# A change to a kernel

A Trainium2 kernel in Tile. Each change is traced through the code before it is run; then its result is given, and at the end why.

## The inputs

From the reference program:

~~~python
kernel_name = 'mk_xattn_ffn_d2_seqx_r8_df4a0a'
~~~

The reference program's inputs, by name, type and shape:

~~~text
x: float32 [64, 64, 128]
ctx_768: float32 [64, 64, 96]
mask_BxS_bf1: bool [64, 64]
mask_BxS2_bf1: bool [64, 64]
L0_xattn_Wq: float32 [128, 128]
L0_xattn_Wk: float32 [96, 128]
L0_xattn_Wv: float32 [96, 128]
L0_xattn_W_film_in: float32 [128, 256]
L0_xattn_b_film_in: float32 [256]
L0_xattn_W_film_out: float32 [128, 256]
L0_xattn_b_film_out: float32 [256]
L0_xattn_g_norm_in: float32 [128]
L0_xattn_b_norm_in: float32 [128]
L0_xattn_g_norm_out: float32 [128]
L0_xattn_b_norm_out: float32 [128]
L0_xattn_g_ffn: float32 [128]
L0_xattn_b_ffn: float32 [128]
L0_xattn_W1: float32 [128, 512]
L0_xattn_b1: float32 [512]
L0_xattn_W2: float32 [512, 128]
L0_xattn_b2: float32 [128]
L0_xattn_log_dt: float32 [128]
L0_xattn_A_re: float32 [128, 64]
L0_xattn_A_im: float32 [128, 64]
L0_xattn_C_re: float32 [128, 64]
L0_xattn_C_im: float32 [128, 64]
L0_xattn_D_skip: float32 [128]
L0_xattn_mod_gate: float32 []
L0_ffn_rw1: float32 [128, 512]
L0_ffn_rb1: float32 [512]
L0_ffn_rw2: float32 [512, 8]
L0_ffn_rb2: float32 [8]
L0_ffn_ew1: float32 [8, 128, 512]
L0_ffn_eb1: float32 [8, 512]
L0_ffn_ew2: float32 [8, 512, 128]
L0_ffn_eb2: float32 [8, 128]
L1_xattn_Wq: float32 [128, 128]
L1_xattn_bq: float32 [128]
L1_xattn_Wk: float32 [96, 128]
L1_xattn_bk: float32 [128]
L1_xattn_Wv: float32 [96, 128]
L1_xattn_bv: float32 [128]
L1_xattn_Wo: float32 [128, 128]
L1_xattn_bo: float32 [128]
L1_xattn_scale: float32 [1]
L1_ffn_Wg: float32 [8, 128]
L1_ffn_W1: float32 [8, 256, 128]
L1_ffn_b1: float32 [8, 256]
L1_ffn_A1: float32 [8, 16, 128]
L1_ffn_B1: float32 [8, 256, 16]
L1_ffn_W2: float32 [8, 128, 256]
L1_ffn_b2: float32 [8, 128]
L1_ffn_A2: float32 [8, 16, 256]
L1_ffn_B2: float32 [8, 128, 16]
L1_ffn_W3: float32 [8, 256, 128]
L1_ffn_b3: float32 [8, 256]
L1_ffn_A3: float32 [8, 16, 128]
L1_ffn_B3: float32 [8, 256, 16]
~~~

## The kernel

This version passes the check below. Parts that the changes do not touch are left out, as marked.

~~~python
import math
from contextlib import ExitStack
import numpy as np
import concourse.bass as bass
import concourse.tile as tile
from concourse import mybir
from concourse._compat import with_exitstack
from concourse.masks import make_identity
F32 = mybir.dt.float32
I32 = mybir.dt.int32
BF16 = mybir.dt.bfloat16
U32 = mybir.dt.uint32
# ... lines 13 to 16 left out
PSUM = bass.MemoryType.PSUM
DRAM = bass.MemoryType.DRAM
P = 128
NT = 32
NG = 8
GT = 4
EPS = 1e-5
TAKEN = -(2.0**127)
MASKED = -1.0e30
E8 = 8
CAP = 512
# ... lines 28 to 34 stand in the diff
TB = 40
LEAD = 8
PV = {}
_at = 0
for _n, _w in (
    ("log_dt", 1), ("D_skip", 1), ("g_ffn", 1), ("b_ffn", 1), ("b1", 4), ("rb1", 4),
# ... lines 41 to 48 left out
for _n, _w in (
    ("mod_gate", 1), ("scale", 1), ("rb2", 8), ("g_in", 128), ("b_in", 128), ("bf_in", 256), ("bf_out", 256),
    ("b2", 128), ("bo", 128), ("g_out", 128), ("b_out", 128),
# ... lines 52 to 56 left out
WV = {}
_at = 0
for _n, _w in (
    ("WF", 512), ("W1", 512), ("W2", 512), ("rw1", 512), ("rw2", 32), ("Wq1", 128), ("Wo1", 128), ("WgT", 8),
# ... lines 61 to 65 left out
def bc(ap, axis, n):
    a = ap.unsqueeze(axis)
    shape = list(a.shape)
    shape[axis] = n
    return a.to_broadcast(shape)
def run(tc, tasks):
    tasks = sorted((t if len(t) == 4 else (*t, 0) for t in tasks), key=lambda t: t[0])
    live = []
    step = tasks[0][0]
    end = object()
    base = tc.cur_priority - step * 1000
    while tasks or live:
        while tasks and tasks[0][0] <= step:
            live.append(tasks.pop(0))
        live.sort(key=lambda t: t[1])
        at = 0
        kept = []
        for t in live:
            tc.cur_priority = first = base + (step + t[3]) * 1000 + at
            if next(t[2], end) is not end:
                kept.append(t)
            at += tc.cur_priority - first
        live = kept
        step += 1
    tc.cur_priority = base + (step + 100) * 1000
def every(n, gen):
    for _ in gen:
        for _ in range(n):
            yield
@with_exitstack
def fused_kernel(ctx: ExitStack, tc: tile.TileContext, d, out):
    nc = tc.nc
    V, A, G, T = nc.vector, nc.scalar, nc.gpsimd, nc.tensor
    cst = ctx.enter_context(tc.tile_pool(name="cst", bufs=1))
    wk = ctx.enter_context(tc.tile_pool(name="wk", bufs=2))
# ... lines 101 to 118 stand in the diff
    ew = l1.enter_context(tc.tile_pool(name="ew", bufs=1, side="right"))
    ewt = ew.tile([P, 2, E8 * 512], F32, name="ewt")
    ew1 = ewt[:, 0, :].rearrange("p (e h) -> p e h", e=E8)
    ew2 = ewt[:, 1, :].rearrange("p (e c k) -> p e c k", e=E8, c=4)
    BT = ewt.rearrange("p a (d b l) -> p (a d) b l", b=2, l=64)
    eb2 = ew.tile([96, E8, P], BF16, name="eb2")
    x_v = d["x"].rearrange("(n p) c -> p n c", p=P)
    out_v = out.rearrange("(n p) c -> p n c", p=P)
    X = [cst.tile([P, GT, P], F32, tag=f"X{g}", name=f"X{g}") for g in range(NG)]
    def load(name, shape, src, eng=nc.sync):
        t = cst.tile(shape, F32, tag=name, name=name)
        eng.dma_start(t, src)
        return t
    nc.sync.dma_start(X[0], x_v[:, 0:GT, :])
# ... lines 133 to 135 left out
    vm8 = cst.tile([64, 64], U8, name="vm8")
    nc.scalar.dma_start(vm8, d["vmask"])
    tm8 = cst.tile([P, 64], U8, name="tm8")
    nc.scalar.dma_start(tm8, d["tmask"])
    cx0 = wa.tile([96, 512], F32, tag="cx", name="cx")
    nc.sync.dma_start(cx0, d["ctxT"][:, 0:512])
    pv = load("pv", [P, NPV], d["pv"])
    XC = [wa.tile([P, 32, 64], F32, tag="XC", name=f"XC{h}", bufs=2) for h in range(2)]
    rv = XC[0].rearrange("p b d -> p (b d)")[:, 0:NR0]
    nc.sync.dma_start(rv, d["rv"][:, 0:NR0].to_broadcast([P, NR0]))
    rvo = wa.tile([P, NRV - NR0], F32, name="rvo", bufs=1)
    nc.sync.dma_start(rvo, d["rv"][:, NR0:NRV].to_broadcast([P, NRV - NR0]))
    w128 = wa.tile([P, NW0], F32, tag="w128", name="w128", bufs=1)
    nc.sync.dma_start(w128, d["w128"][:, 0:NW0])
    w128b = load("w128b", [P, NW - NW0], d["w128"][:, NW0:NW])
    WF, W1, W2, rw1, rw2 = (w128[:, a : a + w] for a, w in list(WV.values())[0:5])
    Wq1, Wo1, WgT = (w128b[:, a - NW0 : a - NW0 + w] for a, w in list(WV.values())[5:8])
    W2 = W2.rearrange("p (c e) -> p c e", e=P)
    rw2 = rw2.rearrange("p (c e) -> p c e", e=E8)
    for g in range(1, NG):
        nc.sync.dma_start(X[g], x_v[:, GT * g : GT * g + GT, :])
    def col(name, i=0):
        a, _ = PV[name]
# ... lines 159 to 162 left out
    def row(name, parts=P):
        a, w = RV[name]
        return rv[0:parts, a : a + w] if a < NR0 else rvo[0:parts, a - NR0 : a - NR0 + w]
    ident = cst.tile([P, P], F32, name="ident")
# ... lines 167 to 171 left out
    def block_mask(name, width, n):
        m = cst.tile([P, n], F32, tag=name, name=name)
        G.affine_select(
            out=m, in_=ones[:, 0:n], compare_op=ALU.is_ge, fill=0.0, base=0,
            pattern=[[-width, n]], channel_multiplier=1,
        )
        G.affine_select(
            out=m, in_=m, compare_op=ALU.is_ge, fill=0.0, base=width - 1,
            pattern=[[width, n]], channel_multiplier=-1,
# ... lines 181 to 183 left out
    mr = cst.tile([P, 2], F32, name="mr")
    V.tensor_tensor(mr, m32[:, 0:4:2], m32[:, 1:4:2], ALU.add)
    mk = cst.tile([P, 2], F32, name="mk")
    V.tensor_tensor(mk, m32[:, 0:2], m32[:, 2:4], ALU.add)
    I2 = cst.tile([P, 64], F32, name="I2")
    V.tensor_tensor(I2, ident[:, 0:64], ident[:, 64:128], ALU.add)
    idb = cst.tile([64, 64], BF16, name="idb")
    V.tensor_copy(idb, ident[0:64, 0:64])
    vmb = cst.tile([64, 64], BF16, name="vmb")
    V.tensor_scalar(vmb, vm8, -1.0, -MASKED, ALU.add, ALU.mult)
    tm4 = cst.tile([P, 64], F32, name="tm4")
    V.tensor_copy(tm4, tm8)
    V.tensor_scalar(tm4, tm4, 0.25, None, ALU.mult)
    scale1 = cst.tile([P, 1], F32, name="scale1")
    V.tensor_copy(scale1, row("scale"))
    ones96 = cst.tile([96, P], BF16, name="ones96")
    G.memset(ones96, 1.0)
    def moments(src, mv=None):
        st = sm.tile([P, GT, 6], F32, tag="st", name="st")
        for j in range(GT):
            V.bn_stats(st[:, j, :], src[:, j, :])
        if mv is None:
            mv = sm.tile([P, GT, 2], F32, tag="mv", name="mv")
# ... lines 207 to 209 left out
    def rsqrt(dst, src, n):
        V.tensor_scalar(dst, src, EPS, None, ALU.add)
        G.tensor_tensor(dst, dst, mhalf[:, 0:n], ALU.pow)
    def ln_stats(src):
        mv = moments(src)
        r = sm.tile([P, 2, GT], F32, tag="rs", name="rs")
        rsqrt(r[:, 0, :], mv[:, :, 1], GT)
        yield
        V.scalar_tensor_tensor(r[:, 1, :], mv[:, :, 0], -1.0, r[:, 0, :], ALU.mult, ALU.mult)
        yield
        return r[:, 0, :], r[:, 1, :]
    def ln_apply(dst, src, rn):
        for j in range(GT):
# ... lines 223 to 235 stand in the diff
            A.copy(xT, t)
        return xT
    st1 = cst.tile([P, NG, GT, 2], F32, name="st1")
    rn1 = cst.tile([P, 3, NG, GT], F32, name="rn1")
    def first_stats(g0, g1):
        for g in range(g0, g1):
            moments(X[g], st1[:, g])
# ... lines 243 to 246 left out
        ve = sm.tile([P, 32], F32, tag="ve", name="ve")[:, 0:n]
# ... lines 248 to 251 left out
        G.tensor_tensor(r, ve, mhalf[:, 0:n], ALU.pow)
        G.tensor_tensor(r1, r1, mhalf[:, 0:n], ALU.pow)
# ... lines 254 to 256 left out
    tri = cst.tile([P, P], F32, name="tri")
    G.affine_select(
        out=tri, in_=ones, compare_op=ALU.is_gt, fill=0.0, base=0, pattern=[[1, P]], channel_multiplier=-1
    )
    m64 = block_mask("m64", 64, 2)
    m8 = block_mask("m8", 8, 16)
    mh = cst.tile([P, 4], F32, name="mh")
# ... lines 264 to 276 stand in the diff
    D1 = [dram.tile([E8 * REG + P, RW], F32, tag=f"D1{h}", name=f"D1{h}") for h in range(2)]
    Y1 = [dram.tile([NTOK, P], F32, tag=f"Y1{h}", name=f"Y1{h}") for h in range(2)]
    Y0_v = Y0.rearrange("(k n p) c -> p k n c", k=2, p=P)
    Y1_v = [y.rearrange("(k n p) c -> p k n c", k=2, p=P) for y in Y1]
    def blank():
        yield
        nc.sync.dma_start(disp.rearrange("(p a) c -> p a c", p=P), bc(empty, 1, NSLOT // P))
        for h in range(2):
            nc.sync.dma_start(D1[h][E8 * REG : E8 * REG + P, :], empty)
        yield
        nc.sync.dma_start(
            Y0.rearrange("(p a) c -> p a c", p=P), bc(empty[:, 0:P], 1, 2 * NTOK // P)
        )
    def split3(dst, src, tmp):
        G.memset(dst, 0.0)
        for i in range(3):
            V.tensor_copy(tmp, src)
            V.tensor_copy(dst[32 * i : 32 * i + 1], tmp[32 * i : 32 * i + 1])
            if i < 2:
                V.tensor_tensor(src, src, tmp, ALU.subtract)
    b5 = cst.tile([96, 6, P], BF16, name="b5")
    rb2 = cst.tile([96, E8], BF16, name="rb2")
    def film_weights():
        mg = row("mod_gate")
        V.tensor_scalar(WF, WF, mg, None, ALU.mult)
        t = [wk.tile([P, 512], F32, tag="h", name="setup", bufs=6) for _ in range(3)]
        wt = t[0][:, 256:384]
        V.tensor_tensor(wt, WF[:, 0:P], row("b_in"), ALU.mult)
        V.tensor_tensor(WF[:, P : 2 * P], WF[:, P : 2 * P], wt, ALU.add)
        V.tensor_tensor(WF[:, 0:P], WF[:, 0:P], row("g_in"), ALU.mult)
        br = [t[i][0:96].rearrange("p (i c) -> p i c", c=P) for i in range(2)]
        for i in range(4):
            V.tensor_scalar(
                br[1][:, i, :], (row("bf_in", 96), row("bf_out", 96))[i // 2][:, (i % 2) * P : (i % 2) * P + P],
                mg[0:96], 1.0 - i % 2, ALU.mult, ALU.add,
            )
        V.tensor_copy(br[0][:, 0, :], row("b2", 96))
        V.tensor_copy(br[0][:, 1, :], row("bo", 96))
        wt2 = br[0][:, 3, :]
        V.tensor_tensor(wt2, br[1][:, 0, :], row("b_in", 96), ALU.mult)
        V.tensor_tensor(br[1][:, 1, :], br[1][:, 1, :], wt2, ALU.add)
        V.tensor_tensor(br[1][:, 0, :], br[1][:, 0, :], row("g_in", 96), ALU.mult)
        yield
        tmp = t[2][0:96].bitcast(BF16)
        split3(b5[:, 0:4, :], br[1], tmp[:, 0:512].rearrange("p (i c) -> p i c", c=P))
        split3(b5[:, 4:6, :], br[0][:, 0:2, :], tmp[:, 512:768].rearrange("p (i c) -> p i c", c=P))
        yield
        rbs = br[0][:, 2, 0:E8]
        V.tensor_copy(rbs, row("rb2", 96))
        split3(rb2, rbs, tmp[:, 768 : 768 + E8])
    def s4d_kernel():
# ... lines 328 to 334 left out
        def tt(o, a, b, op, eng=G):
# ... lines 336 to 373 left out
        sn, sh = s("sn"), s("sh")
        A.activation(sn, th, AF.Sin)
        A.activation(sh, th, AF.Sin, scale=0.5)
# ... lines 377 to 399 left out
        tt(ta, ta, tb, ALU.subtract, V)
# ... lines 401 to 404 left out
        ta, tb = s("pa"), s("pb")
        def level(o, u, v, z0, z1, op, L):
            for i in range(0, L, 16):
                j = min(L, i + 16)
                tt(t1[:, i:j], v[:, i:j], bc(z1, 1, j - i), ALU.mult)
                if j - i > 8:
                    yield
                tt(o[:, L + i : L + j], u[:, i:j], bc(z0, 1, j - i), ALU.mult)
# ... lines 413 to 417 left out
        while L < 64:
            yield from level(Wr, Wr, Wi, zr, zi, ALU.subtract, L)
            if L < 32:
                yield from level(Wi, Wi, Wr, zr, zi, ALU.add, L)
# ... lines 422 to 424 left out
                tt(zr2, ta, tb, ALU.subtract)
# ... lines 426 to 431 left out
        G.memset(kp[:, 0:64], 0.0)
        V.tensor_reduce(kp[:, 64:128], Wr, AX.X, ALU.add)
        V.tensor_tensor(kp[:, 64:65], kp[:, 64:65], col("D_skip"), ALU.add)
        nc.sync.dma_start(kpad.rearrange("d (r i) -> d r i", r=16), bc(kp, 1, 16))
        for dh in range(2):
            G.memset(BT[64 * dh : 64 * dh + 64, :, 1 - dh, :], 0.0)
        yield
        for dh in range(2):
            base = kpad[64 * dh : 64 * dh + 64, :]
            for a in range(0, 64, 16):
                nc.sync.dma_start(
                    BT[64 * dh + a : 64 * dh + a + 16, :, dh, :],
                    bass.AP(
                        tensor=base.tensor, offset=base.offset + 64 - a, ap=[[P - 1, 16], [16 * P, 64], [1, 64]]
# ... lines 446 to 453 stand in the diff
            nc.sync.dma_start(ew1[:, e, :], d["ew1"][e])
            nc.sync.dma_start(ew2[:, e, :, :], d["ew2"][e].rearrange("(c p) k -> p c k", p=P))
        yield
    SC0 = 1.0 / float(np.sqrt(32).astype(np.float32))
    shared = [{} for _ in range(NG)]
    def prepare0(g):
        sh = shared[g]
        if g == 1:
            first_stats(2, NG)
        cx = wa.tile([96, 512], F32, tag="cx", name="cx") if g > 0 else cx0
        if g > 0:
# ... lines 465 to 486 stand in the diff
        for pp in range(2):
# ... lines 488 to 498 stand in the diff
    minus = wa.tile([P, 1], F32, name="minus", bufs=1)
    G.memset(minus, -1.0)
    am = [wa.tile([P, 2, 2, 64], F32, tag=f"am{i}", name=f"am{i}", bufs=1) for i in range(2)]
    for i in range(2):
        G.memset(am[i], 0.0)
    def attn0(g, pp):
        sh = shared[g]
        s_ps = ps()
# ... lines 507 to 514 stand in the diff
        mx = wa.tile([P, 8, 4, 8], F32, tag="mx", name="mx", bufs=3)
        rep = wa.tile([P, 8, 64], F32, tag="rep", name="rep", bufs=3)
        e = wa.tile([P, 8, 64], F32, tag="e", name="e", bufs=3)
        nmx = sm.tile([P, 8], F32, tag="nmx", name="nmx")
        for n in range(4):
            for r in range(8):
                cur = s if n == 0 else rep
                V.max(mx[:, r, n, :], cur[:, r, :])
                V.match_replace(rep[:, r, :], mx[:, r, n, :], cur[:, r, :], TAKEN)
                if r % 4 == 3:
                    if n == 0:
                        V.tensor_scalar(nmx[:, r - 3 : r + 1], mx[:, r - 3 : r + 1, 0, 0], -SC0, None, ALU.mult)
                        for i in range(4):
                            A.activation(
                                e[:, r - 3 + i, :], s[:, r - 3 + i, :], AF.Exp, bias=nmx[:, r - 3 + i : r - 2 + i],
# ... lines 530 to 532 left out
        den = sm.tile([P, 8], F32, tag="den", name="den")
        top = wa.tile([P, 32], F32, tag="top", name="top")
        for r in range(8):
            A.activation(
                top, mx[:, r].rearrange("p n k -> p (n k)"), AF.Exp, bias=nmx[:, r : r + 1], scale=SC0,
                accum_out=den[:, r : r + 1],
            )
        A.activation(rep, rep, AF.Relu, bias=minus, scale=2.0 / TAKEN)
        G.tensor_tensor(e, e, rep, ALU.mult)
        yield
        V.reciprocal(den, den)
        V.tensor_tensor(
            den.rearrange("p (b h) -> p b h", h=2), den.rearrange("p (b h) -> p b h", h=2),
            bc(tm4[:, 8 * g + 4 * pp : 8 * g + 4 * pp + 4], 2, 2), ALU.mult,
        )
        G.tensor_tensor(e, e, bc(den, 2, 64), ALU.mult)
        eh = e.rearrange("p (b h) k -> p b h k", h=2)
# ... lines 550 to 556 stand in the diff
                start=True, stop=True,
            )
        z = wa.tile([P, 2, P], F32, tag="z", name="z")
        for jj in range(2):
            A.activation(
                z[:, jj, :], X[g][:, 2 * pp + jj, :], AF.Copy, scale=rn1[:, 2, g, 2 * pp + jj : 2 * pp + jj + 1]
            )
        yield
        for b2 in range(2):
# ... lines 566 to 572 stand in the diff
                start=True, stop=True,
            )
# ... lines 575 to 581 stand in the diff
        V.tensor_tensor(xf, z, f[:, :, P : 2 * P], ALU.add)
        n0 = 8 * (g % 4) + 4 * pp
        for b2 in range(2):
            for dh in range(2):
                nc.sync.dma_start(
# ... lines 587 to 605 stand in the diff
                    start=True, stop=True,
                )
                if dd % 8 == 7:
                    yield
# ... lines 610 to 618 stand in the diff
                nc.sync.dma_start(
                    Y[64 * b2 : 64 * b2 + 64, :, 64 * dh : 64 * dh + 64],
                    XC[g // 4][64 * dh : 64 * dh + 64, n0 + b2 : n0 + 8 : 2, :],
                )
# ... lines 623 to 629 stand in the diff
            V.tensor_tensor(xp, yp, f[:, :, 0:P], ALU.mult)
# ... lines 631 to 682 stand in the diff
    def top2(lg):
        mx = sm.tile([P, GT, 8], F32, tag="mx8", name="mx8")
        ix = sm.tile([P, GT, 8], U32, tag="ix8", name="ix8")
        for j in range(GT):
            V.max(mx[:, j, :], lg[:, j, :])
            V.max_index(ix[:, j, :], mx[:, j, :], lg[:, j, :])
        ef = sm.tile([P, 2, GT], F32, tag="ef", name="ef")
        V.tensor_copy(ef, ix[:, :, 0:2].rearrange("p j k -> p k j"))
        oh = sm.tile([P, 2, GT, E8], F32, tag="oh", name="oh")
# ... lines 692 to 704 stand in the diff
        )
        yield
        po = sm.tile([P, 2, GT, E8], F32, tag="po", name="po")
        V.tensor_tensor(
            po, oh, bc(p_ps[:, 0 : GT * E8].rearrange("p (j e) -> p j e", e=E8), 1, 2), ALU.mult
        )
# ... lines 711 to 746 stand in the diff
        V.tensor_tensor(sidx[:, :, n0:n1], pos, pc, ALU.add)
# ... lines 748 to 762 stand in the diff
            tc.declare_no_dep(q.ins, o.ins, reason="the writes are to different rows")
        scattered[dst.name].append(q)
    tasks = [(0, 1, film_weights()), (0, 2, every(2, s4d_kernel()), 0), (2, 2, blank(), 0)]
    for g in range(NG):
        first = 16 * g
# ... lines 768 to 778 stand in the diff
    for n, k in (("t", 2), ("m", 4), ("s", 2)):
        banks[n] = ctx.enter_context(tc.tile_pool(name=f"l{n}", bufs=k, space=PSUM, reuse_waits="tile"))
    def pm():
        return banks["m"].tile([P, 512], F32, tag="m", name="pm")
    WE = lw.tile([P, E8, 516], F32, name="WE")
    W1e, W3e = WE[:, :, 0:256], WE[:, :, 256:512]
# ... lines 785 to 789 left out
    V.tensor_copy(WE[:, :, 514:516], cols("lb3").rearrange("p (e c) -> p e c", c=2))
    wf = ctx.enter_context(tc.tile_pool(name="wf", bufs=2, reuse_waits="tile"))
    we = l1.enter_context(tc.tile_pool(name="we", bufs=2, side="right", reuse_waits="tile"))
    def expert(e):
        dx = we.tile([P, 4, RW], F32, tag="dx", name="dx", bufs=4)
        nc.sync.dma_start(dx, disp[e * CAP : (e + 1) * CAP, :].rearrange("(s p) c -> p s c", p=P))
# ... lines 796 to 807 stand in the diff
        for c in range(4):
            h_ps = pm()
            T.matmul(h_ps, ew1[:, e, c * P : (c + 1) * P], dT, start=True, stop=True)
            yield
            hc = wk.tile([P, 512], F32, tag="h", name="hc", bufs=6)
            if c % 2:
                V.tensor_scalar(hc, h_ps, col("eb1", 4 * e + c), 0.0, ALU.add, ALU.max)
            else:
                A.activation(hc, h_ps, AF.Relu, bias=col("eb1", 4 * e + c))
            h.append(hc)
        yield
        o = pm()
        T.matmul(o, ones96, bc(eb2[:, e, :], 1, 4), start=True, stop=False)
        for c in range(4):
            for j in range(4):
                T.matmul(
                    o[:, j * P : (j + 1) * P], h[c][:, j * P : (j + 1) * P], ew2[:, e, c, :],
                    start=False, stop=(c == 3 and j == 3),
                )
        yield
        eo = wf.tile([P, 4, P], F32, tag="e1", name="eo", bufs=4)
# ... lines 829 to 835 stand in the diff
    km = lw.tile([P, 4], F32, name="km")
    V.tensor_scalar(km, mh, col("bk"), None, ALU.mult)
    vmk = lw.tile([P, 8, 2, 8], F32, name="vmk")
    for a in range(2):
        V.tensor_copy(vmk[:, :, a, :], m64[:, a : a + 1].unsqueeze(2).to_broadcast([P, 8, 8]))
    smk = lw.tile([P, 4, 2, 2], F32, name="smk")
    for a in range(2):
        V.tensor_copy(smk[:, :, a, :], m64[:, a : a + 1].unsqueeze(2).to_broadcast([P, 4, 2]))
    Vz = [lw.tile([P, 8, 16, 9], F32, tag=f"Vz{i}", name=f"Vz{i}") for i in range(2)]
    for i in range(2):
        V.tensor_copy(
            Vz[i][:, :, :, 8], bc(vmk[:, :, :, 0].rearrange("p a b -> p (a b)"), 1, 8)
        )
    def merge():
        for e in range(0, E8, 2):
            low = wf.tile([80, 2, 384], F32, tag="low", name="low", bufs=1)
            lo = {}
            for i, n in enumerate("132"):
# ... lines 854 to 870 left out
            for i in range(2):
                for c in range(2):
                    at = (2 * i + c) * P
                    T.matmul(
                        u[:, at : at + P], lo["A2"][:, i, c * P : (c + 1) * P], lo["B2"][:, i, :],
# ... lines 876 to 880 left out
    kept = [{} for _ in range(NG)]
    def keys1(g):
        sh = kept[g]
        cx = wf.tile([96, 8, 2, 64], F32, tag="cx1", name="cx1")
# ... lines 885 to 892 left out
        sh["Kz"] = Kz = wf.tile([P, 8, 4, 64], F32, tag="Kz", name="Kz")
# ... lines 894 to 912 left out
    def queries1(g):
        sh = kept[g]
# ... lines 915 to 919 left out
        rn = yield from ln_stats(X[g])
# ... lines 921 to 925 left out
        xT = evacuate(t)
        yield
        q = pm()
        T.matmul(q, Wq1, xT, start=True, stop=True)
        yield
        sh["Qz"] = Qz = wf.tile([P, 8, 4, 64], F32, tag="Qz", name="Qz")
# ... lines 932 to 937 left out
    def attn1(g, j):
        sh = kept[g]
# ... lines 940 to 957 left out
        for bb in range(2):
# ... lines 959 to 962 left out
            eT = wf.tile([P, 512], F32, tag="eT", name="eT")
# ... lines 964 to 973 left out
        rc = sm.tile([P, 2, 16], F32, tag="rc", name="rc")
        V.reciprocal(rc.rearrange("p b h -> p (b h)"), a9[:, :, 8])
        V.tensor_tensor(rc, rc, bc(smk.rearrange("p a b c -> p (a b c)"), 1, 2), ALU.mult)
        on = wf.tile([P, 2, P], F32, tag="on", name="on")
        V.tensor_tensor(
            on.rearrange("p b (h c) -> p (b h) c", c=8), a9[:, :, 0:8],
            bc(rc.rearrange("p b h -> p (b h)"), 2, 8), ALU.mult,
        )
        yield
        o_ps = ps()
        for bb in range(2):
            T.matmul(o_ps[:, 64 * bb : 64 * bb + 64], on[:, bb, :], I2, start=True, stop=True)
        if j == 0:
            sh["oT"] = wf.tile([P, 512], F32, tag="oT", name="oT", bufs=1)
        oT = sh["oT"]
        yield
        A.activation(oT[:, j * P : (j + 1) * P], o_ps[:, 0:P], AF.Identity, bias=col("bv"))
# ... lines 991 to 994 left out
        T.matmul(o, ones96, bc(b5[:, 5, :], 1, GT), start=True, stop=False)
# ... lines 996 to 1000 left out
        V.tensor_tensor(X[g], o.rearrange("p (j c) -> p j c", j=GT), X[g], ALU.add)
        yield
        yield from gate1(g)
    cum1 = [lw.tile([P, NT // 2 + 1, E8], F32, tag=f"cum1{h}", name=f"cum1{h}") for h in range(2)]
    for h in range(2):
        V.memset(cum1[h][:, 0, :], 0.0)
    sidx1 = lw.tile([P, 2, NT], I32, name="sidx1")
    def gate1(g):
# ... lines 1009 to 1015 stand in the diff
        t = to_features(xr[0])
        yield
        xT = evacuate(t)
        yield
        l_ps = pt()
        for j in range(GT):
            T.matmul(l_ps[:, j * E8 : (j + 1) * E8], xT[:, j * P : (j + 1) * P], WgT, start=True, stop=True)
        yield
        lg = sm.tile([P, GT, E8], F32, tag="lg", name="lg")
        V.tensor_copy(lg, l_ps[:, 0 : GT * E8].rearrange("p (j e) -> p j e", e=E8))
        mx, oh, ef = top2(lg)
        pos = yield from queue(oh, cum1[half], GT * gh)
        V.scalar_tensor_tensor(sidx1[:, :, n0:n1], ef, float(REG), pos, ALU.mult, ALU.add)
        w = sm.tile([P, 2, GT], F32, tag="pw", name="pw")
        V.tensor_tensor(w[:, 0, :], mx[:, :, 1], mx[:, :, 0], ALU.subtract)
# ... lines 1031 to 1036 left out
        for k in range(2):
            V.tensor_copy(xr[k][:, :, WT], w[:, k, :])
            V.tensor_copy(xr[k][:, :, DEST].bitcast(I32), tok1[:, k, GT * gh : GT * gh + GT])
            V.memset(xr[k][:, :, FLAG:RW], 0.0)
        yield
        for k in range(2):
            for j in range(GT):
                scatter(D1[half], xr[k][:, j, :], sidx1[:, k, n0 + j : n0 + j + 1], E8 * REG)
                yield
    tok1 = lw.tile([P, 2, NT // 2], I32, name="tok1")
    G.iota(tok1, pattern=[[NTOK // 2, 2], [P, NT // 2]], base=0, channel_multiplier=1)
    b2s = lw.tile([96, E8 * P], BF16, name="b2s")
    tmp = wf.tile([96, 2, E8 * P], F32, tag="Kz", name="tmp")
    nc.sync.dma_start(tmp[:, 0, :], d["lb2"].to_broadcast([96, E8 * P]))
# ... lines 1051 to 1053 left out
    G.iota(it8, pattern=[[1, TB], [0, E8]], base=0, channel_multiplier=0, allow_small_or_imprecise_dtypes=True)
    itp = lw.tile([1, TB], F32, name="itp")
    G.iota(itp, pattern=[[P, TB]], base=0, channel_multiplier=0, allow_small_or_imprecise_dtypes=True)
    ire = lw.tile([1, E8], F32, name="ire")
    G.iota(ire, pattern=[[REG, E8]], base=0, channel_multiplier=0, allow_small_or_imprecise_dtypes=True)
    le8 = lw.tile([1, E8, E8], F32, name="le8")
    G.affine_select(
        out=le8, in_=bc(ones[0:1, 0:E8], 1, E8), compare_op=ALU.is_ge, fill=0.0, base=0,
        pattern=[[1, E8], [-1, E8]], channel_multiplier=0,
# ... lines 1063 to 1094 left out
    def ffn1(half, t):
        wh = late2["wh"]
        at = nc.sync.value_load(tr[half][0:1, t : t + 1], min_val=0, max_val=E8 * REG)
        dx = wh.tile([P, RW], F32, tag="dx1", name="dx1", bufs=6)
# ... lines 1099 to 1106 left out
        xT = wh.tile([P, P], F32, tag="xT1", name="xT1", bufs=3)
# ... lines 1108 to 1139 left out
    def swap():
        l1.close()
        late2["wh"] = ctx.enter_context(tc.tile_pool(name="wh", bufs=2, side="right", reuse_waits="tile"))
        yield
    tasks = [(3 * e, 0, expert(e)) for e in range(E8)]
# ... lines 1145 to 1222 left out
~~~

## The check

Each version is built for the chip and then run in the instruction-level simulator with its race detector on. The run must end, and the outputs must be finite and agree with the reference within bounds. A version can fail by a data race, a semaphore race, a deadlock, NaN or inf, wrong values, a read of memory that it has not written, or a refusal by the build. The simulator fills memory that was never written with NaN and refuses most reads of bytes that still belong to an earlier tile. Tile gives a tile its slot at its first write; tiles of one tag take their slots in the order in which the code first writes them, while other ready work may be reordered; a deadlock over slots is found when the kernel is built.

## Change 1, to the kernel above

~~~diff
--- before.py
+++ after.py
@@ -28,7 +28,7 @@
 NSLOT = E8 * CAP
 NTOK = NT * P
 RW = 132
-DEST, WT, FLAG = P, P + 1, P + 2
+DEST, WT, FLAG, TOK = P, P + 1, P + 2, P + 3
 NOWHERE = 1 << 20
 REG = NTOK // 2 + P
 NT1 = NT + E8 - 1
@@ -101,18 +101,16 @@
     sm = ctx.enter_context(tc.tile_pool(name="sm", bufs=3))
     dram = ctx.enter_context(tc.tile_pool(name="dram", bufs=1, space=DRAM))
     banks = {}
+    def bank(n, shape=(P, 512)):
+        return banks[n].tile(list(shape), F32, tag=n, name=f"ps{n}")
     def pt():
-        return banks["t"].tile([P, 512], F32, tag="t", name="pt")
-    def pa():
-        return banks["a"].tile([P, 512], F32, tag="a", name="pa")
-    def pb():
-        return banks["b"].tile([P, 512], F32, tag="b", name="pb")
+        return bank("t")
     def ps(shape=(P, 512)):
-        return banks["s"].tile(list(shape), F32, tag="s", name="ps")
+        return bank("s", shape)
     def w4(tag, pool=wk, **kw):
         return pool.tile([P, GT, P], F32, tag=tag, name=tag, **kw)
     l0 = ExitStack()
-    for n, k in (("a", 2), ("b", 2), ("t", 2), ("s", 2)):
+    for n, k in (("s", 2), ("q", 1), ("a", 1), ("t", 1), ("b", 2), ("o", 1)):
         banks[n] = l0.enter_context(tc.tile_pool(name=f"ps{n}", bufs=k, space=PSUM))
     wa = l0.enter_context(tc.tile_pool(name="wa", bufs=2))
     l1 = ExitStack()
@@ -223,13 +221,13 @@
             A.activation(
                 dst[:, j, 0:P], src[:, j, :], AF.Identity, bias=rn[1][:, j : j + 1], scale=rn[0][:, j : j + 1]
             )
-    def to_features(src):
-        t = pt()
+    def to_features(src, to="t"):
+        t = bank(to)
         for j in range(GT):
             T.transpose(t[:, j * P : (j + 1) * P], src[:, j, 0:P], ident)
         return t
-    def evacuate(t, **kw):
-        xT = wk.tile([P, 512], F32, tag="xT", name="xT", bufs=3)
+    def evacuate(t, pool=None, **kw):
+        xT = (pool or wk).tile([P, 512], F32, tag="xT", name="xT", bufs=2 if pool else 3)
         if kw:
             A.activation(xT, t, AF.Identity, **kw)
         else:
@@ -264,13 +262,14 @@
     V.tensor_reduce(mh, m8.rearrange("p (r h) -> p h r", h=4), AX.X, ALU.add)
     iota8 = cst.tile([P, E8], F32, name="iota8")
     G.iota(iota8, pattern=[[1, E8]], base=0, channel_multiplier=0, allow_small_or_imprecise_dtypes=True)
-    tok = cst.tile([P, 2, NT], I32, name="tok")
-    G.iota(tok, pattern=[[NTOK, 2], [P, NT]], base=0, channel_multiplier=1)
+    tok = cst.tile([P, NT], F32, name="tok")
+    G.iota(tok, pattern=[[P, NT]], base=0, channel_multiplier=1, allow_small_or_imprecise_dtypes=True)
     empty = cst.tile([P, RW], F32, name="empty")
     G.memset(empty, 0.0)
     nowhere = cst.tile([P, 1], I32, name="nowhere")
     G.memset(nowhere, NOWHERE)
     V.tensor_copy(empty[:, DEST : DEST + 1].bitcast(I32), nowhere)
+    V.tensor_copy(empty[:, TOK : TOK + 1], nowhere)
     kpad = dram.tile([P, 16 * P], F32, name="kpad")
     disp = dram.tile([NSLOT, RW], F32, name="disp")
     Y0 = dram.tile([2 * NTOK, P], F32, name="Y0")
@@ -446,8 +445,8 @@
                     ),
                 )
     def expert_weights():
-        ebs = wa.tile([96, E8 * P], F32, tag="Y", name="ebs")
-        ebt = wa.tile([96, E8 * P], BF16, tag="Y", name="ebt")
+        t = wa.tile([P, 32, 64], F32, tag="XC", name="XC2", bufs=2).rearrange("p b d -> p (b d)")
+        ebs, ebt = t[0:96, 0 : E8 * P], t[0:96, E8 * P :].bitcast(BF16)[:, 0 : E8 * P]
         nc.sync.dma_start(ebs, d["eb2"].to_broadcast([96, E8 * P]))
         split3(eb2.rearrange("p e c -> p (e c)"), ebs, ebt)
         for e in range(E8):
@@ -465,22 +464,22 @@
             nc.sync.dma_start(cx, d["ctxT"][:, 512 * g : 512 * g + 512])
             yield
             yield
-        k = pa()
+        k = bank("q")
         T.matmul(k, Wk0, cx, start=True, stop=True)
         kv = k.rearrange("p (b k) -> p b k", k=64)
         sh["Km"], sh["Qm"] = ([
-            wa.tile([P, 4, 2, 64], F32, tag=n, name=n, bufs=3) for _ in range(2)
+            wa.tile([P, 4, 2, 64], F32, tag=n, name=n, bufs=4) for _ in range(2)
         ] for n in ("Km", "Qm"))
         ln_apply(X[g], X[g], (rn1[:, 0, g, :], rn1[:, 1, g, :]))
         yield
         for pp in range(2):
             for hh in range(2):
                 A.activation(sh["Km"][pp][:, :, hh, :], kv[:, 4 * pp : 4 * pp + 4, :], AF.Copy, scale=mk[:, hh : hh + 1])
-        t = to_features(X[g])
-        yield
-        xT = evacuate(t)
-        yield
-        q = pa()
+        t = to_features(X[g], "q")
+        yield
+        xT = evacuate(t, wa)
+        yield
+        q = bank("q")
         T.matmul(q, Wq0, xT, start=True, stop=True)
         yield
         qv = q.rearrange("p (b q) -> p b q", q=64)
@@ -488,11 +487,11 @@
             for r2 in range(2):
                 A.activation(sh["Qm"][pp][:, :, r2, :], qv[:, 4 * pp : 4 * pp + 4, :], AF.Copy, scale=mr[:, r2 : r2 + 1])
         yield
-        v = pa()
+        v = bank("q")
         for j in range(GT):
             T.matmul(v[:, j * P : (j + 1) * P], cx[:, j * P : (j + 1) * P], Wv0, start=True, stop=True)
         yield
-        sh["Vg"] = Vg = w4("Vg", wa, bufs=2)
+        sh["Vg"] = Vg = w4("Vg", wa, bufs=3)
         A.copy(Vg.rearrange("p j c -> p (j c)"), v)
         sh["cT"] = wa.tile([P, 512], F32, tag="cT", name="cT", bufs=8)
         sh["xf"] = w4("xf", wa)
@@ -507,8 +506,8 @@
         for i in range(4):
             b = 8 * g + 4 * pp + i
             at = s_ps[:, i * P : (i + 1) * P]
-            T.matmul(at, idb[:, b : b + 1].to_broadcast([64, P]), bc(vmb, 1, 2), start=True, stop=False)
-            T.matmul(at, sh["Qm"][pp][:, i, :, :], sh["Km"][pp][:, i, :, :], start=False, stop=True)
+            T.matmul(at, sh["Qm"][pp][:, i, :, :], sh["Km"][pp][:, i, :, :], start=True, stop=False)
+            T.matmul(at, idb[:, b : b + 1].to_broadcast([64, P]), bc(vmb, 1, 2), start=False, stop=True)
         s = s_ps.rearrange("p (r k) -> p r k", k=64)
         for _ in range(LEAD):
             yield
@@ -550,7 +549,7 @@
         es = wa.tile([P, 4, 64], F32, tag="es", name="es")
         G.tensor_tensor(es, eh[:, :, 0, :], eh[:, :, 1, :], ALU.add)
         yield
-        t = pa()
+        t = bank("a")
         for jj in range(2):
             T.matmul(
                 t[:, 64 * jj : 64 * jj + 64], es[:, 2 * jj : 2 * jj + 2, :].rearrange("p b k -> p (b k)"), I2,
@@ -566,7 +565,7 @@
             r = slice(64 * b2, 64 * b2 + 64)
             A.copy(am[pp][r, :, b2, :], t[r, 0:P].rearrange("p (j q) -> p j q", j=2))
         yield
-        c = pa()
+        c = bank("a")
         for jj in range(2):
             T.matmul(
                 c[:, P * jj : P * jj + P], sh["Vg"][:, 2 * pp + jj, :], am[pp][:, jj].rearrange("p b q -> p (b q)"),
@@ -575,7 +574,7 @@
         yield
         A.copy(sh["cT"][:, 256 * pp : 256 * pp + 256], c[:, 0:256])
         yield
-        f = film(g, pp, 0, pa)
+        f = film(g, pp, 0, "a")
         yield
         xf = sh["xf"][:, 2 * pp : 2 * pp + 2, :]
         V.tensor_tensor(z, z, f[:, :, 0:P], ALU.mult)
@@ -587,19 +586,19 @@
                     XC[g // 4][64 * dh : 64 * dh + 64, n0 + b2 : n0 + 4 : 2, :],
                     xf[64 * b2 : 64 * b2 + 64, :, 64 * dh : 64 * dh + 64],
                 )
-    def film(g, pp, which, bank):
-        f_ps = bank()
-        T.matmul(f_ps, ones96, bc(b5[:, 2 * which : 2 * which + 2, :], 1, 2), start=True, stop=False)
+    def film(g, pp, which, which_bank):
+        f_ps = bank(which_bank)
         for jj in range(2):
             j = 2 * pp + jj
             T.matmul(
                 f_ps[:, jj * 256 : (jj + 1) * 256], shared[g]["cT"][:, j * P : (j + 1) * P],
-                WF[:, 256 * which : 256 * which + 256], start=False, stop=(jj == 1),
+                WF[:, 256 * which : 256 * which + 256], start=(jj == 0), stop=False,
             )
+        T.matmul(f_ps, ones96, bc(b5[:, 2 * which : 2 * which + 2, :], 1, 2), start=False, stop=True)
         return f_ps.rearrange("p (j c) -> p j c", j=2)
     def conv(h):
         for d0 in range(0, 64, 16):
-            y = (pb, ps)[h]()
+            y = bank("bs"[h])
             for dd in range(16):
                 T.matmul(
                     y[:, dd * 32 : (dd + 1) * 32], BT[:, d0 + dd].rearrange("p b l -> p (b l)"), XC[h][:, :, d0 + dd],
@@ -610,9 +609,9 @@
             A.copy(XC[h][:, :, d0 : d0 + 16].rearrange("p b d -> p d b"), y.rearrange("p (d b) -> p d b", d=16))
     def post0(g):
         sh = shared[g]
-        bank = pa if g in (5, 7) else pb
+        bt, bh, bo = "tbo" if g < 4 or g % 2 == 0 else "qsa"
         eng = G if g < 4 else V
-        Y = w4("Y", wa)
+        Y = w4("Y", wa, bufs=2)
         n0 = 8 * (g % 4)
         for b2 in range(2):
             for dh in range(2):
@@ -623,7 +622,7 @@
         yield
         xs = w4("xs", wa, bufs=3)
         for pp in range(2):
-            f = film(g, pp, 1, bank)
+            f = film(g, pp, 1, bo)
             yield
             yp = Y[:, 2 * pp : 2 * pp + 2, :]
             xp = xs[:, 2 * pp : 2 * pp + 2, :]
@@ -631,52 +630,50 @@
             V.tensor_tensor(xp, xp, f[:, :, P : 2 * P], ALU.add)
         eng.tensor_tensor(xs, xs, X[g], ALU.add)
         nc.sync.dma_start(X[g], x_v[:, GT * g : GT * g + GT, :])
+        G.tensor_tensor(X[g], X[g], bc(row("b_out"), 1, GT), ALU.add)
         yield
         rn = yield from ln_stats(xs)
-        hn = w4("hn", wa)
+        hn = w4("hn", wa, bufs=3)
         ln_apply(hn, xs, rn)
         yield
-        t = to_features(hn)
+        t = to_features(hn, bt)
         yield
         hT = evacuate(t, scale=col("g_ffn"), bias=col("b_ffn"))
         yield
-        gl = yield from hidden(W1, hT, AF.Gelu, "b1", bank)
-        o = bank()
-        T.matmul(o, ones96, bc(b5[:, 4, :], 1, GT), start=True, stop=False)
-        for c in range(4):
+        o = bank(bo)
+        def second(c, hc):
             for j in range(GT):
                 T.matmul(
-                    o[:, j * P : (j + 1) * P], gl[c][:, j * P : (j + 1) * P], W2[:, c, :],
-                    start=False, stop=(c == 3 and j == GT - 1),
+                    o[:, j * P : (j + 1) * P], hc[:, j * P : (j + 1) * P], W2[:, c, :], start=(c == 0 and j == 0), stop=False
                 )
-            if c % 2:
-                yield
+            if c == 3:
+                T.matmul(o, ones96, bc(b5[:, 4, :], 1, GT), start=False, stop=True)
+        yield from hidden(W1, hT, AF.Gelu, "b1", bh, second)
         V.tensor_tensor(xs, o.rearrange("p (j c) -> p j c", j=GT), xs, ALU.add)
         yield
         rn = yield from ln_stats(xs)
-        on = w4("hn", wa)
+        on = w4("hn", wa, bufs=3)
         ln_apply(on, xs, rn)
         yield
         eng.tensor_tensor(on, on, bc(row("g_out"), 1, GT), ALU.mult)
         yield
-        eng.tensor_tensor(on, on, bc(row("b_out"), 1, GT), ALU.add)
-        yield
         eng.tensor_tensor(X[g], X[g], on, ALU.add)
         yield
-        yield from route(g, bank)
-    def hidden(w, xT, func, bias, bank):
-        hs = []
-        h_ps = bank()
+        yield from route(g, bt, bh, bo)
+    def hidden(w, xT, func, bias, bh, second):
+        last = None
         for c in range(4):
+            h_ps = bank(bh)
             T.matmul(h_ps, w[:, c * P : (c + 1) * P], xT, start=True, stop=True)
-            nxt = bank() if c < 3 else None
+            if last:
+                second(*last)
             yield
             hc = wk.tile([P, 512], F32, tag="h", name="hc", bufs=6)
             A.activation(hc, h_ps, func, bias=col(bias, c))
-            hs.append(hc)
-            h_ps = nxt
-        yield
-        return hs
+            last = c, hc
+        yield
+        second(*last)
+        yield
     sidx = cst.tile([P, 2, NT], I32, name="sidx")
     cum = cst.tile([P, NT + 1, E8], F32, name="cum")
     V.memset(cum[:, 0, :], 0.0)
@@ -692,13 +689,13 @@
         for k in range(2):
             V.tensor_tensor(oh[:, k], bc(iota8, 1, GT), bc(ef[:, k, :], 2, E8), ALU.is_equal)
         return mx, oh, ef
-    def queue(oh, cum, n0):
+    def queue(oh, cum, n0, bt="t"):
         sel = sm.tile([P, GT, E8], F32, tag="sel", name="sel")
         V.tensor_tensor(sel, oh[:, 0], oh[:, 1], ALU.add)
         for j in range(GT):
             V.tensor_tensor(cum[:, n0 + j + 1, :], cum[:, n0 + j, :], sel[:, j, :], ALU.add)
         yield
-        p_ps = pt()
+        p_ps = bank(bt)
         T.matmul(p_ps[:, 0 : GT * E8], tri, sel.rearrange("p j e -> p (j e)"), start=True, stop=False)
         T.matmul(
             p_ps[:, 0 : GT * E8], ones, cum[:, n0 : n0 + GT, :].rearrange("p j e -> p (j e)"), start=False, stop=True
@@ -711,36 +708,35 @@
         pos = sm.tile([P, 2, GT], F32, tag="pos", name="pos")
         V.tensor_reduce(pos, po, AX.X, ALU.add)
         return pos
-    def route(g, bank):
+    def route(g, bt, bh, bo):
         n0, n1 = GT * g, GT * g + GT
         rn = yield from ln_stats(X[g])
-        xr = [wk.tile([P, GT, RW], F32, tag=f"xr{k}", name=f"xr{k}") for k in range(2)]
-        ln_apply(xr[0], X[g], rn)
-        nc.sync.dma_start(xr[1][:, :, 0:P], xr[0][:, :, 0:P])
-        yield
-        t = to_features(xr[0])
+        xr = wk.tile([P, GT, RW], F32, tag="xr0", name="xr")
+        ln_apply(xr, X[g], rn)
+        yield
+        t = to_features(xr, bt)
         yield
         xT = evacuate(t)
         yield
-        hr = yield from hidden(rw1, xT, AF.Relu, "rb1", bank)
-        l_ps = pt()
-        T.matmul(l_ps[:, 0 : GT * E8], ones96, bc(rb2, 1, GT), start=True, stop=False)
-        for c in range(4):
+        l_ps = bank(bo)
+        def second(c, hc):
             for j in range(GT):
                 T.matmul(
-                    l_ps[:, j * E8 : (j + 1) * E8], hr[c][:, j * P : (j + 1) * P], rw2[:, c, :],
-                    start=False, stop=(c == 3 and j == GT - 1),
+                    l_ps[:, j * E8 : (j + 1) * E8], hc[:, j * P : (j + 1) * P], rw2[:, c, :],
+                    start=(c == 0 and j == 0), stop=False,
                 )
-        yield
+            if c == 3:
+                T.matmul(l_ps[:, 0 : GT * E8], ones96, bc(rb2, 1, GT), start=False, stop=True)
+        yield from hidden(rw1, xT, AF.Relu, "rb1", bh, second)
         lg = sm.tile([P, GT, E8], F32, tag="lg", name="lg")
         V.tensor_copy(lg, l_ps[:, 0 : GT * E8].rearrange("p (j e) -> p j e", e=E8))
         mx, oh, ef = top2(lg)
         yield
-        for k in range(2):
-            V.tensor_tensor(xr[k][:, :, WT], mx[:, :, 1], mx[:, :, 0], ALU.subtract)
-            V.memset(xr[k][:, :, FLAG:RW], 1.0 - k)
-            V.tensor_copy(xr[k][:, :, DEST].bitcast(I32), tok[:, k, n0:n1])
-        pos = yield from queue(oh, cum, n0)
+        V.tensor_tensor(xr[:, :, WT], mx[:, :, 1], mx[:, :, 0], ALU.subtract)
+        V.memset(xr[:, :, DEST], 0.0)
+        V.tensor_copy(xr[:, :, FLAG], ef[:, 0, :])
+        V.tensor_copy(xr[:, :, TOK], tok[:, n0:n1])
+        pos = yield from queue(oh, cum, n0, bt)
         pc = sm.tile([P, 2, GT], F32, tag="pc", name="pc")
         V.scalar_tensor_tensor(pc, ef, float(CAP), pos, ALU.mult, ALU.add)
         V.tensor_scalar(pos, pos, float(CAP), 65536.0, ALU.is_ge, ALU.mult)
@@ -748,15 +744,18 @@
         yield
         for k in range(2):
             for j in range(GT):
-                scatter(disp, xr[k][:, j, :], sidx[:, k, n0 + j : n0 + j + 1], NSLOT)
+                scatter(disp, xr[:, j, :], sidx[:, k, n0 + j : n0 + j + 1], NSLOT)
                 if g < NG - 1:
                     yield
     scattered = {}
     def scatter(dst, rows, idx, n):
+        at = tc.cur_priority
+        tc.cur_priority = at + 1000 * 0
         q = G.indirect_dma_start(
             out=dst[:, :], out_offset=bass.IndirectOffsetOnAxis(ap=idx, axis=0),
             in_=rows, in_offset=None, bounds_check=n - 1, oob_is_err=False,
         )
+        tc.cur_priority = at + 1
         alone(dst, q)
     def alone(dst, q):
         for o in scattered.setdefault(dst.name, []):
@@ -768,11 +767,11 @@
         tasks += [(first - 8, 0, prepare0(g), 0), (first, 0, attn0(g, 0), 0), (first + 8, 0, attn0(g, 1), 0)]
     for h in range(2):
         done = 16 * (4 * h + 3) + 16 + LEAD + 9
-        tasks.append((done, 1, conv(h), 20))
+        tasks.append((done, 1, conv(h), 0))
         if h:
-            tasks.append((done + 9, 2, expert_weights(), 20))
+            tasks.append((done + 9, 2, expert_weights(), 0))
         for g in range(4):
-            tasks.append((done + 9 + (16, 8)[h] * g, 1, post0(4 * h + g), 40))
+            tasks.append((done + 9 + (16, 8)[h] * g, 1, post0(4 * h + g), 0))
     run(tc, tasks)
     l0.close()
     lw = ctx.enter_context(tc.tile_pool(name="lw", bufs=1, reuse_waits="tile"))
@@ -796,12 +795,17 @@
         yield
         t = to_features(dx)
         w = sm.tile([P, 2, 4], F32, tag="ew", name="ew")
+        one = sm.tile([P, 2, 4], F32, tag="one", name="one", bufs=4)
+        dest = sm.tile([P, 4], I32, tag="dest", name="dest", bufs=4)
+        V.tensor_scalar(one[:, 0, :], dx[:, :, FLAG], float(e), None, ALU.is_equal)
+        V.tensor_scalar(one[:, 1, :], one[:, 0, :], -float(NTOK), float(NTOK), ALU.mult, ALU.add)
+        V.tensor_tensor(dest, dx[:, :, TOK], one[:, 1, :], ALU.add)
         A.activation(w[:, 0, :], dx[:, :, WT], AF.Exp)
         yield
         dT = evacuate(t)
         V.tensor_scalar(w[:, 1, :], w[:, 0, :], 1.0, None, ALU.add)
         V.reciprocal(w[:, 1, :], w[:, 1, :])
-        V.tensor_tensor(w[:, 0, :], w[:, 0, :], dx[:, :, FLAG], ALU.max)
+        V.tensor_tensor(w[:, 0, :], w[:, 0, :], one[:, 0, :], ALU.max)
         V.tensor_tensor(w[:, 0, :], w[:, 0, :], w[:, 1, :], ALU.mult)
         yield
         h = []
@@ -829,7 +833,7 @@
         V.tensor_tensor(eo, o.rearrange("p (j c) -> p j c", j=4), bc(w[:, 0, :], 2, P), ALU.mult)
         yield
         for j in range(4):
-            scatter(Y0, eo[:, j, :], dx[:, j, DEST : DEST + 1].bitcast(I32), 2 * NTOK)
+            scatter(Y0, eo[:, j, :], dest[:, j : j + 1], 2 * NTOK)
     qm = lw.tile([P, 2, 4], F32, name="qm")
     V.tensor_scalar(qm[:, 0, :], m32, scale1, None, ALU.mult)
     V.tensor_scalar(qm[:, 1, :], qm[:, 0, :], col("bq"), None, ALU.mult)
@@ -1009,7 +1013,7 @@
         half, gh = g // 4, g % 4
         n0, n1 = GT * g, GT * g + GT
         rn = yield from ln_stats(X[g])
-        xr = [wk.tile([P, GT, RW], F32, tag=f"xr{k}", name=f"xr{k}") for k in range(2)]
+        xr = [p.tile([P, GT, RW], F32, tag=f"xr{k}", name=f"xr{k}", bufs=2) for k, p in enumerate((wk, wf))]
         ln_apply(xr[0], X[g], rn)
         nc.sync.dma_start(xr[1][:, :, 0:P], xr[0][:, :, 0:P])
         yield
~~~

### Trace

1. The hunks in order.
- `TOK = P + 3` = 131, inside `RW = 132`.
- `bank(n)` replaces `pa`/`pb`. Pools become s2 q1 a1 t1 b2 o1.
- `to_features(src, to)`; `evacuate(t, pool)` with a `wa` tag `xT`, 2 bufs.
- `tok` becomes [P, 32] F32; `empty` gets a TOK value.
- `expert_weights` staging moves to a third `XC` tile.
- `prepare0` uses bank q; Km/Qm go to 4 bufs, Vg to 3.
- Scores: QK opens the group, mask closes it. `attn0` uses bank a.
- `film`, the FFN output and the router put the bias matmul last.
- `post0` takes a triple of banks, adds `b_out` to X early, hn 3 bufs. `hidden` takes a callback.
- `route` keeps one `xr` with FLAG = first expert, TOK = token. `queue` takes a bank.
- `scatter` sets priorities; task offsets become 0.
- `expert` adds tiles `one` and `dest`; `gate1` takes xr1 from `wf`.

2. PSUM count: 2+1+1+1+2+1 = 8 banks, each tile [P,512] F32 = 2 KiB. The limit is 8. Later pools t2+m4+s2 = 8, with `banks["t"]` and `banks["s"]` reassigned before use; `pm` is untouched. String unpacking `"tbo"`/`"qsa"` gives existing keys, and `"bs"[h]` gives b or s. Left-out lines could still name `pa`; no printed line does.

3. Are the bias-last groups right? In `film`, jj=0 has start=True on columns 0:256, which clears the bits of the whole bank in all four quadrants and sets 0:256. jj=1 has start=False on 256:512, bits clear, so it overwrites. The ones96 matmul then finds all 512 columns set and adds. The Trainium skill's PSUM page describes this idiom: only the first matmul in the bank has the flag, later ones with disjoint columns overwrite.

4. Could jj=1 be issued ahead of jj=0? They touch disjoint columns, but of one bank of one tile, where Tile keeps two TensorE instructions in queue order. Both read `WF` and a `cT` whose 256-column half comes from one `A.copy`; jj=0 is traced first and takes the slot. In `second(0, hc)`, the four j write one bank of one tile, so j=0 also goes first. c=3, j=3 precedes the bias, which overlaps every column. The router group uses columns 0:32 in the same way.

5. Scores: for i=0, QK start=True on columns 0:128, then mask start=False adds on the same columns. i=1 start=True clears the bank's bits after i=0's group is complete; data stays. Unmasked entries add 0, masked entries add -1e30. All four sums survive.

6. Slots of single banks. In `prepare0`, bank q carries k, t, q, v; each is drained by activations that need none of the later q tiles. In `attn0`, bank a carries t, c, f, each drained by a copy or V ops before its successor is needed. Neither forms a cycle.

7. Bank o across two `post0` tasks, 16 steps apart. Counting from a task's start: films at 1 and 2, `hidden` c=0 at 9, first `second` at 10, last at 14, drain at 15; router c=0 at 26, first `l_ps` write at 27. The next task's o is first written at 16+10 = 26 and drained at 31. So `l_ps(g)` waits for o(g+1). Does o(g+1) need anything held by g? hc order is (g+1,0),(g,0),(g+1,1),(g,1),(g+1,2),(g,2),(g+1,3),(g,3). Six bufs hold the first six; (g+1,3) needs the slot of (g+1,0), freed by o(g+1)'s own matmuls. (g,3) does not wait on (g,0): it takes the next slot that o(g+1)'s own matmuls free, such as that of (g+1,1). The h_ps tile of (g+1,3) on b comes before that of (g,3) in code: step 28 against 29. o(g+1) finishes; the chain unwinds.

8. For g≥4 the spacing is 8. g=4,6 use tbo and g=5,7 use qsa. Pair 4/6 overlaps in steps 25 to 31, pair 5/7 in 33 to 39, so the same six-buffer count applies. Bank s is shared by `conv(1)`, ending near step 153, and by tasks 5 and 7 later; the tiles of `conv(1)` drain by copy, the `h_ps` tiles of tasks 5 and 7 by activation. Bank t holds features or `p_ps`, drained by evacuation or by the `po` multiply.

9. The XC2 tile takes the slot of XC[0]. Who still reads XC[0]? `rv` is a view of it for early rows, and `post0(0..3)` copies Y from it. `post0(3)` issues its Y DMAs at 81+9+48 = 138; `expert_weights` starts at 145+9 = 154. Its first write waits for all accessors' release. XC[1] keeps the other slot. Sizes: 2048 F32 columns; `ebs` takes 0:1024, `ebt` takes 1024 bf16 in the second half; no overlap.
The `b_out` row is the last in RV; its exact side of NR0 is in left-out lines. If it lay below NR0, the earlier code would already have read it from an overwritten buffer in `post0`, so the passing values show it in `rvo`.

10. `X[g]` is reloaded by DMA, then GpSimd adds `b_out` in SBUF, then `on` is added later: x + b_out + on·g_out. Same sum; the tile accesses order DMA, G and V.

11. Dispatch record. Columns 0:128 by `ln_apply`, 128 memset 0, 129 WT, 130 FLAG, 131 TOK: all 132 written before the scatter. Token 5 with experts 3 and 6: the row lands in both. In expert 3, one0 = 1, one1 = -4096+4096 = 0, dest = 5. In expert 6, one0 = 0, one1 = 4096, dest = 4101, equal to the old `tok[:,1]`. Last token 4095 gives at most 8191, below 8192. The weight for first choice is max(exp(WT), 1) = 1, for second exp(WT), each then times 1/(1 + exp(WT)): unchanged.

12. Blank slots: FLAG 0, TOK 1048576.0. For e=0 dest = 1048576, for others 1052672; both exceed 8191 and are skipped. Both are exact in fp32, and the I32 output converts whole numbers. WT=0 keeps the values finite. D1's blank tail now has TOK nonzero; its reader `ffn1` is partly left out, while the DEST pattern there is unchanged.

13. Are the undeclared orders between scatters still valid? Each (token, k) still has its own row, since the two experts differ. Both `disp` scatters read `xr`, and its slot frees only after both. `dest` and `one` have 4 bufs and are released after their readers. New V ops are SBUF F32 operands, but for the I32 `dest` and `nowhere`, legal.

14. `gate1` draws xr0 from wk and xr1 from wf, both [P,4,132], both pools open by then. wk loses 2×2112 bytes, wf gains the same.

15. Space in the first phase: Km/Qm +4 KiB, Vg +2, xT +4, hn +2, Y tag -4, xr1 -4.1: about +4 KiB. The total cannot be formed from the printed lines.

16. Weighing: no printed line yields a failure. The riskiest new access is the start=False matmul onto unopened columns, closed by `start=(c == 0 and j == 0)` clearing the whole bank first. Remaining doubt lies in the unseen space total and the left-out uses of removed names. The forecast is a pass.

Verdict before the run: it passes the check (chance of passing: 77 in 100).

### Result

The version passed the check.

## Why change 1 passed

A near version read memory that it had not written, or went out of bounds:

~~~text
RuntimeError: Attempt to read data for sbuf tensor xr_2650 (id: 272) accessed memory that's partially uninitialized
~~~

From that version to this one (the hunks that bear on the fault; 20 others are left out):

~~~diff
--- before.py
+++ after.py
@@ -735,7 +734,8 @@
         yield
         V.tensor_tensor(xr[:, :, WT], mx[:, :, 1], mx[:, :, 0], ALU.subtract)
+        V.memset(xr[:, :, DEST], 0.0)
         V.tensor_copy(xr[:, :, FLAG], ef[:, 0, :])
         V.tensor_copy(xr[:, :, TOK], tok[:, n0:n1])
-        pos = yield from queue(oh, cum, n0)
+        pos = yield from queue(oh, cum, n0, bt)
         pc = sm.tile([P, 2, GT], F32, tag="pc", name="pc")
         V.scalar_tensor_tensor(pc, ef, float(CAP), pos, ALU.mult, ALU.add)
~~~

The place most easily broken is column 128 of the dispatch row. The old `route` filled it with `V.tensor_copy(xr[k][:, :, DEST].bitcast(I32), tok[:, k, n0:n1])`. The new record carries the token in `TOK`, and `expert` computes `dest` from `FLAG` and `TOK`, so nothing there needs `DEST`. Yet `scatter(disp, xr[:, j, :], ...)` still sends the whole row of `RW = 132` columns. `V.memset(xr[:, :, DEST], 0.0)` keeps it written. With it, `ln_apply` writes columns 0 to 127, and `DEST`, `WT`, `FLAG` and `TOK` write 128 to 131.

The near version has the other three column writes but not that memset. Its message names sbuf tensor `xr_2650` as partially uninitialized, which fits the one missing column. The reader is likely the indirect DMA in `scatter`, since `to_features` reads only `0:P`; the message does not name the instruction.

The rule comes from the check and the message: a DMA's read of SBUF must cover only written bytes, even where no later instruction uses the value.

The reordered PSUM groups hold for another reason. In `film` and both `second` callbacks the first matmul alone starts the group. The first matmul on each of the other, disjoint column ranges overwrites, later ones on the same columns (c = 1 to 3 in `second`) add, and the bias comes last. The Trainium skill's PSUM page allows this.

The trace in hindsight. The forecast was right. Step 11 decided it: it listed all 132 columns, with "128 memset 0", before the scatter. Step 16 ranked the PSUM start flags as the riskiest access, while the near run points to the `DEST` column; that is a matter of ranking, and step 11 had closed the real risk. Step 4 rested on queue order within one bank of one tile for the order of the first matmuls, and step 9 on the earlier pass for where `b_out` lies relative to `NR0`. Step 15 left the space total open, and steps 2 and 12 rested partly on left-out lines. The pass settles that the build found space and no slot deadlock, that no removed name is still called, and that the values agree. It does not settle a run on a chip, which is not run.

To carry over. When a record's field moves to another column but the whole row is still sent by DMA, list every column of the row and its writer, including the column that no reader uses any more.
